# A change to a kernel

A Trainium2 kernel in raw Bass. Each change is traced through the code before it is run; then its result is given, and at the end why.

## The inputs

From the reference program:

~~~python
kernel_name = 'mk_lm_tower_d1_tok_ids512_r4_09cfe0'
~~~

The reference program's inputs, by name, type and shape:

~~~text
x: int32 [16, 256]
L0_tok_W: float32 [128, 50257]
L0_tok_b: float32 [128]
L0_attn_omega: float32 [128]
L0_attn_log_gamma: float32 [128]
L0_attn_dt: float32 []
L0_attn_W_psi: float32 [256, 128]
L0_attn_b_psi: float32 [256]
L0_attn_W_phi: float32 [256, 128]
L0_attn_b_phi: float32 [256]
L0_attn_W_bs: float32 [128, 128]
L0_attn_b_bs: float32 [128]
L0_attn_W_btx: float32 [128, 128]
L0_attn_b_btx: float32 [128]
L0_attn_W_bth: float32 [128, 256]
L0_attn_b_bth: float32 [128]
L0_attn_w_gate: float32 [1, 128]
L0_attn_b_gate: float32 [1]
L0_attn_tau: float32 [1]
L0_attn_beta: float32 [1]
L0_attn_mimo_w: float32 [16, 8, 8]
L0_attn_band_idx: int32 [4, 32]
L0_ffn_Ws: float32 [128, 8]
L0_ffn_bs: float32 [8]
L0_ffn_W1: float32 [8, 128, 512]
L0_ffn_b1: float32 [8, 512]
L0_ffn_W2: float32 [8, 512, 128]
L0_ffn_b2: float32 [8, 128]
~~~

## The kernel

This version passes the check below. Parts that the changes do not touch are left out, as marked.

~~~python
from contextlib import ExitStack
import numpy as np
import concourse.bass as bass
from concourse import mybir
ALU = mybir.AluOpType
ACT = mybir.ActivationFunctionType
AX = mybir.AxisListType
F32 = mybir.dt.float32
I32 = mybir.dt.int32
P = 128
BATCH, SEQ, D = 16, 256, 128
T = BATCH * SEQ
TILES = T // P
GT = 4
GN = GT * P
GB = GN // SEQ
G = T // GN
BANDS = 4
BW = D // BANDS
E = 8
F = 512
FC = F // P
REGION = T + P
DUMMY = E * REGION
SLOTS = TILES + E
RC = D + 4
LN_EPS = 1e-5
NORM_EPS2 = 1e-24
TWO_PI = 2.0 * np.pi
PI_A = 6.28125
PI_B = float(np.float32(TWO_PI - PI_A))
PI_C = float(TWO_PI - PI_A - PI_B)
ROUND = 12582912.0
W_PSI, W_PHI, W_BS, W_BTX, W_BTH, W_GATE, W_MIMO, W_PHIN = 0, 2, 4, 5, 6, 8, 9, 10
NW = 12
(C_BPSI, C_BPHI, C_BBS, C_BBTX, C_BBTH, C_OMEGA, C_LGAM, C_DT, C_BGATE, C_TAU, C_BETA) = (0, 2, 4, 5, 6, 7, 8, 9, 10, 11, 12)
NC = 13
K_ADT, K_NR, K_R, K_NBG, K_BT, K_TINV, K_BETA, K_RL, K_T = range(9)
def lm_tower(nc, ids, emb, emb_b, wcat, vecs, band, gate_ws, gate_bs, w1, b1, w2, b2, out):
    sorted_rows = nc.dram_tensor("sorted_rows", [DUMMY + P, RC], F32, kind="Internal").ap()
    out_rows = out.rearrange("b l d -> (b l) d")
    with ExitStack() as ctx:
        def sb(name, shape, dt=F32):
            return ctx.enter_context(nc.sbuf_tensor(name, shape, dt))
        def sem(name):
            return ctx.enter_context(nc.semaphore(name))
        bank = [ctx.enter_context(nc.psum_tensor(f"bank{i}", [P, 512], F32)) for i in range(8)]
        idx = sb("idx", [P, TILES], I32)
        embb = sb("embb", [P, D])
        W = sb("W", [P, NW, P])
# ... lines 51 to 54 left out
        gbs = sb("gbs", [P, E])
        w1s = sb("w1s", [P, E, F])
        w2s = sb("w2s", [P, E, FC * D])
        b1s = sb("b1s", [P, E, F])
        b2s = sb("b2s", [P, E, D])
        kv = sb("kv", [P, 9])
        ident = sb("ident", [P, P])
        upper = sb("upper", [P, P])
        ones = sb("ones", [P, P])
        iota_p = sb("iota_p", [P, 1])
        iota_t = sb("iota_t", [P, SEQ])
        tab = sb("tab", [P, 3, SEQ])
        decay = sb("decay", [P, 2 * GB, SEQ])
        selz = sb("selz", [P, 3, 3 * BANDS])
        sel5 = sb("sel5", [P, BANDS + 1])
        selT = sb("selT", [3 * BANDS, 2, P])
        mimoC = sb("mimoC", [3 * BANDS, P])
        wq = sb("wq", [P, 2, BANDS + 1])
        bq = sb("bq", [P, 2, BANDS])
        bphib = sb("bphib", [P, 2, P])
        tokid = sb("tokid", [P, TILES])
        expb = sb("expb", [P, E])
        eights = sb("eights", [P, E])
        padrow = sb("padrow", [P, RC])
        rows_buf = sb("rows_buf", [P, SLOTS * RC])
        feat = rows_buf[:, 0:TILES * D].rearrange("p (a b) -> p a b", b=D)
        xr = rows_buf[:, :].rearrange("p (a b) -> p a b", b=RC)
# ... lines 82 to 85 left out
        xn = sb("xn", [P, GT, D])
        xT = sb("xT", [P, 4, GN])
        rot = sb("rot", [P, 4, GN])
        ang = rot[:, 0, :].rearrange("p (a t) -> p a t", a=2)
        psi = sb("psi", [P, 2, 2, GN])
        gate = sb("gate", [P, 2, GN])
        sp_a = sb("sp_a", [P, 2, GN])
        sp_m = sb("sp_m", [P, 2, GN])
        sp_l = sb("sp_l", [P, 2, GN])
        ga = sb("ga", [P, GN])
        wg = sb("wg", [P, GN])
        u = sb("u", [P, 2, GN])
        g_s = sb("g_s", [P, 2, GN])
        hprev = sb("hprev", [P, 2 * GB, SEQ + 1])
        hpad = sb("hpad", [P, 2 * GB, SEQ + 2])
        fir = sb("fir", [P, 2, GN])
        rnd = fir[:, :, 0:SEQ]
        H = sb("H", [P, 3, 2, GN])
        hsq = sb("hsq", [P, 2, GN])
        xp = sb("xp", [P, 4, GN])
        NSTAT = 10
        st = sb("st", [P, GT, NSTAT, BANDS + 1])
        bt_ = sb("bnd_t", [P, 20, GT, 2, BANDS])
        t12 = sb("t12", [P, GT, 3 * BANDS])
        t12T = sb("t12T", [3 * BANDS, GN])
        e4 = sb("e4", [P, 2, GT, BANDS])
        lns = sb("lns", [P, 2, GT])
        uu = sb("uu", [P, 2, GN])
        row = sb("row", [P, 2, GT, RC])
        hf = sb("hf", [P, GT, D])
        bnd = sb("bnd", [P, GT, 6])
        mvd = sb("mvd", [P, GT, 2])
        ds_ = sb("ds_", [P, 4, GT])
        x2 = sb("x2", [P, GT, D])
        x2T = sb("x2T", [P, GN])
        lg = sb("lg", [P, GT, E])
        lt = sb("lt", [P, 4, GT, E])
        ex = sb("ex", [P, GT, E])
        oh = sb("oh", [P, GT, E])
        lm = sb("lm", [P, 4, GT])
        pos = sb("pos", [P, 3, GT, E])
        posi = sb("posi", [P, 2, GT], I32)
        base = sb("base", [P, 2, E])
        mp = sb("mp", [P, 8, E])
        mcmp = fir[:, 0, 0:E * TILES].rearrange("p (a b) -> p a b", b=TILES)
        mcmp2 = fir[:, 1, 0:SLOTS * E].rearrange("p (a b) -> p a b", b=E)
        mt = sb("mt", [P, 7, SLOTS])
        iota_s = sb("iota_s", [P, SLOTS])
# ... lines 134 to 136 left out
                           for r in range(2) for c in (0, 2 * P))
        tick = sb("tick", [P, 1])
        yid = sb("yid", [P, 2, 1], I32)
        names = (
            "idx_in embb_in setup_in weights_in gathered0 gathered1 "
            "pads_made consts_made angles_made lgam_exp decay_log tables_made sel_made sel_turned setup_made "
            "z_stats z_factors xn_made xn_turned xT_made "
            "psi_proj psi_read gate_proj gate_exp gate_made bs_proj bs_read sp1_made w1_made hprev_made "
            "bth_proj bth_read sp2_made w2_made H_made hsq_made phi_proj prod_made "
            "stats_sum stats_copied logits4 exps4 sum4 lnsum4 log4 soft4 t12_made t12_turned t12_copied spread uu_made mixed "
            "h2_stats x2_made x2_turned x2T_made router_logits logits_read shifted8 exps8 onehot_made "
            "ranks_made pos_made scattered0 scattered1 "
            "plan_made padded rows_in0 rows_in1 rows_in2 rows_in3 rows_in4 rows_in5 rows_in6 rows_in7 "
            "y2_made y2_turned y2T_made hidden hidden_b hidden_g hidden_turned hT_made y_sum y_made "
            "put0 put1 put_ticks y_steps rows_ready "
            "pool_steps act_steps dve_steps f_act_steps").split()
        S = {n: sem(n) for n in names}
        class Steps:
            def __init__(self, eng, name):
                self.eng, self.sem, self.n = eng, S[name], 0
            def go(self, ins):
                self.n += 1
                ins.then_inc(self.sem, 1)
            def wait(self):
                self.eng.wait_ge(self.sem, self.n)
            def __call__(self, ins):
                self.go(ins)
                self.wait()
        def wait(eng, name, n):
            if n > 0:
                eng.wait_ge(S[name], min(n, G))
        def bc(ap, axis, shape):
            return ap.unsqueeze(axis).broadcast_to(shape)
        def rsqrt(step, eng, y, v, t):
            step(eng.tensor_scalar(y.bitcast(I32), v.bitcast(I32), -0.5, 1597463007.0, ALU.mult, ALU.add))
            for _ in range(3):
                step(eng.tensor_tensor(t, y, y, ALU.mult))
                step(eng.tensor_tensor(t, t, v, ALU.mult))
                step(eng.tensor_scalar(t, t, -0.5, 1.5, ALU.mult, ALU.add))
                step(eng.tensor_tensor(y, y, t, ALU.mult))
        def tiles(buf, g):
            return buf[:, g * GT:(g + 1) * GT]
        def at(buf, i):
            if isinstance(i, int):
                return buf[:, i, :]
            return buf[:, bass.ds(i, 1), :].rearrange("p a b -> p (a b)")
        def expert(eng, t):
            return eng.value_load(plan[0:1, t:t + 1] if isinstance(t, int) else plan[0:1, bass.ds(t, 1)],
                                  min_val=0, max_val=E - 1)
        def pipeline(eng, stages):
            first, last = 6, SLOTS - 2
            def slot(t, k, whole):
                for lead, stage in stages:
                    if whole or 0 <= t + k + lead < SLOTS:
                        stage(t + k + lead, (k + lead) % 2)
# ... lines 192 to 224 left out
            def load(t, k):
                r = sp.value_load(plan[0:1, bass.ds(SLOTS + t, 1)], min_val=0, max_val=DUMMY)
                sp.dma_start(at(xr, t), sorted_rows[bass.ds(r, P), :]).then_inc(S[f"rows_in{k}"], 16)
# ... lines 228 to 240 left out
        def _(pool):
# ... lines 242 to 244 left out
            def gather(g):
                for t in range(g * GT, (g + 1) * GT):
                    pool.indirect_dma_start(
                        out=feat[:, t, :], out_offset=None, in_=emb,
                        in_offset=bass.IndirectOffsetOnAxis(ap=idx[:, t:t + 1], axis=0),
                    ).then_inc(S[f"gathered{g % 2}"], 16)
            gather(0)
            step(pool.memset(padrow[:, :], 0.0))
            pool.memset(padrow[:, D + 3:D + 4], float(T)).then_inc(S["pads_made"], 1)
            kw = dict(allow_small_or_imprecise_dtypes=True)
            step(pool.memset(ones[:, :], 1.0))
            step(pool.memset(ident[:, :], 0.0))
            step(pool.memset(upper[:, :], 1.0))
            step(pool.affine_select(out=ident[:, :], in_=ident[:, :], compare_op=ALU.not_equal, fill=1.0,
                                    base=0, pattern=[[-1, P]], channel_multiplier=1))
            step(pool.affine_select(out=upper[:, :], in_=upper[:, :], compare_op=ALU.is_gt, fill=0.0,
                                    base=0, pattern=[[1, P]], channel_multiplier=-1))
            step(pool.iota(iota_p[:, :], pattern=[[0, 1]], base=0, channel_multiplier=1, **kw))
            step(pool.iota(iota_t[:, :], pattern=[[1, SEQ]], base=0, channel_multiplier=0, **kw))
            step(pool.iota(iota_s[:, :], pattern=[[1, SLOTS]], base=0, channel_multiplier=0, **kw))
            step(pool.iota(tokid[:, :], pattern=[[P, TILES]], base=0, channel_multiplier=1, **kw))
            step(pool.iota(expb[:, :], pattern=[[REGION, E]], base=0, channel_multiplier=0, **kw))
            step(pool.iota(eights[:, :], pattern=[[-1, E]], base=E, channel_multiplier=0, **kw))
            step(pool.memset(hprev[:, :, :], 0.0))
            step(pool.memset(hpad[:, :, :], 0.0))
            step(pool.memset(selz[:, :, :], 0.0))
            step(pool.memset(sel5[:, :], 1.0))
            step(pool.memset(decay[:, :, :], 1.0))
            step(pool.memset(decay[:, :, 0:1], 0.0))
            pool.memset(base[:, 0, :], 0.0).then_inc(S["consts_made"], 1)
            gather(1)
            def z_factors(g):
                p = g % 2
                pool.wait_ge(S["z_stats"], g + 1)
                if g >= 2:
                    pool.wait_ge(S["xn_made"], g - 1)
# ... lines 281 to 292 left out
            B = lambda k: bt_[:, k, :, :, :]
# ... lines 294 to 297 left out
            def bands_a(g):
                pool.wait_ge(S["stats_copied"], g + 1)
                if g == 0:
                    pool.wait_ge(S["setup_made"], 1)
                s1, s2, x12, x34, q = (st[:, :, 2 * k:2 * k + 2, 0:BANDS] for k in range(5))
                v, t2 = v2(1), v2(3)
                step(ts(m, st[:, :, 0:2, BANDS], 1.0 / D, 0.0, ALU.mult, ALU.add))
                step(ts(v, st[:, :, 2:4, BANDS], 1.0 / D, 0.0, ALU.mult, ALU.add))
                step(tt(t2, m, m, ALU.mult))
                step(tt(v, v, t2, ALU.subtract))
# ... lines 308 to 310 left out
                Q = B(5)
# ... lines 312 to 343 left out
                tt(e4[:, 0, :, :], ab, mx[:, :, 2:3].broadcast_to([P, GT, BANDS]), ALU.subtract)\
                    .then_inc(S["logits4"], 1)
            def bands_b(g):
                pool.wait_ge(S["exps4"], g + 1)
                ex4, sm, ck, fn, mf = e4[:, 1, :, :], v4(18), v4(13), B(12), B(10)
                step(tt(sm[:, :, 0:2], ex4[:, :, 0:2], ex4[:, :, 2:4], ALU.add))
                tt(lns[:, 0, :], sm[:, :, 0], sm[:, :, 1], ALU.add).then_inc(S["sum4"], 1)
                pool.wait_ge(S["lnsum4"], g + 1)
                tt(e4[:, 0, :, :], e4[:, 0, :, :], bc(lns[:, 1, :], 2, [P, GT, BANDS]), ALU.subtract)\
                    .then_inc(S["log4"], 1)
                pool.wait_ge(S["soft4"], g + 1)
                step(ts(ck, ex4, float(BANDS) / BW, None, ALU.mult))
                step(tt(fn, al, bc(ck, 2, full), ALU.mult))
# ... lines 357 to 360 left out
                if g >= 1:
                    pool.wait_ge(S["t12_turned"], g)
                step(ts(t12[:, :, 0:BANDS], fn[:, :, 0, :], 1.0, 0.0, ALU.mult, ALU.add))
                step(ts(t12[:, :, BANDS:2 * BANDS], fn[:, :, 1, :], -1.0, 0.0, ALU.mult, ALU.add))
                tt(t12[:, :, 2 * BANDS:], mf[:, :, 1, :], mf[:, :, 0, :], ALU.subtract).then_inc(S["t12_made"], 1)
            def scatter(g):
                p = g % 2
                pool.wait_ge(S["pos_made"], g + 1)
                for j in range(GT):
                    pool.indirect_dma_start(
                        out=sorted_rows, out_offset=bass.IndirectOffsetOnAxis(ap=posi[:, p, j:j + 1], axis=0),
                        in_=row[:, p, j, :], in_offset=None,
                    ).then_inc(S[f"scattered{p}"], 16)
            def next_gather(g):
                pool.wait_ge(S[f"gathered{g % 2}"], 16 * GT * (g // 2))
                gather(g)
# ... lines 377 to 392 left out
            def put(t, k):
                if not (isinstance(t, int) and t == 0):
                    pool.wait_ge(S["put_ticks"], t)
                pool.wait_ge(S["y_made"], t + 1)
                tt(tick[:, :], ones[:, 0:1], ones[:, 0:1], ALU.mult).then_inc(S["put_ticks"], 1)
                pool.indirect_dma_start(
                    out=out_rows, out_offset=bass.IndirectOffsetOnAxis(ap=yid[:, k, :], axis=0),
                    in_=yo[:, k, :], in_offset=None, bounds_check=T - 1, oob_is_err=False,
                ).then_inc(S[f"put{k}"], 16)
            for k in range(2):
# ... lines 403 to 407 left out
        def _(act):
            A = act.activation
# ... lines 410 to 414 left out
            act.wait_ge(S["angles_made"], 1)
            A(tab[:, 0:2, :], ang[:, :, :], ACT.Sin).then_inc(S["tables_made"], 1)
            A(tab[:, 2, :], ang[:, 0, :], ACT.Sin).then_inc(S["tables_made"], 1)
            def xT_copy(g):
                act.wait_ge(S["xn_turned"], g + 1)
                wait(act, "stats_sum", g - 3)
                A(xT[:, g % 4, :], bank[6][:, :], ACT.Copy).then_inc(S["xT_made"], 1)
            def gate_exp(g):
                act.wait_ge(S["gate_proj"], g + 1)
                if g == 0:
                    act.wait_ge(S["setup_made"], 1)
                A(ga[:, :], bank[2][:, :], ACT.Exp, bias=kv[:, K_NBG:K_NBG + 1], scale=-1.0)\
                    .then_inc(S["gate_exp"], 1)
            def gate_rest(g):
                p = g % 2
                act.wait_ge(S["gate_exp"], g + 1)
                if g >= 2:
                    act.wait_ge(S["w2_made"], g - 1)
                step(A(gate[:, p, :], ga[:, :], ACT.Ln, bias=1.0))
                A(gate[:, p, :], gate[:, p, :], ACT.Exp, scale=-1.0).then_inc(S["gate_made"], 1)
            def softplus(g, k, proj, read, used, done, x, bias):
                act.wait_ge(S[proj], g + 1)
                if g >= 1:
                    act.wait_ge(S[used], g)
                step.go(A(sp_m[:, k, :], x[:, :], ACT.Relu, bias=bias))
                A(sp_a[:, k, :], x[:, :], ACT.Abs, bias=bias).then_inc(S[read], 1)
                act.wait_ge(S[read], g + 1)
                step(A(sp_a[:, k, :], sp_a[:, k, :], ACT.Exp, scale=-1.0))
                A(sp_l[:, k, :], sp_a[:, k, :], ACT.Ln, bias=1.0).then_inc(S[done], 1)
            def exps4(g):
                act.wait_ge(S["logits4"], g + 1)
                A(e4[:, 1, :, :], e4[:, 0, :, :], ACT.Exp).then_inc(S["exps4"], 1)
                act.wait_ge(S["sum4"], g + 1)
                A(lns[:, 1, :], lns[:, 0, :], ACT.Ln).then_inc(S["lnsum4"], 1)
                act.wait_ge(S["log4"], g + 1)
                A(e4[:, 1, :, :], e4[:, 0, :, :], ACT.Exp).then_inc(S["soft4"], 1)
            xT_copy(0)
            xT_copy(1)
            for i in range(G + 5):
                if 0 <= i - 3 < G:
                    act.wait_ge(S["t12_turned"], i - 2)
                    wait(act, "mixed", i - 3)
                    A(t12T[:, :], bank[7][0:3 * BANDS, :], ACT.Copy).then_inc(S["t12_copied"], 1)
                if 0 <= i - 1 < G:
                    softplus(i - 1, 1, "bth_proj", "bth_read", "w2_made", "sp2_made", bank[6], kv[:, K_BT:K_BT + 1])
                if 0 <= i < G:
                    gate_exp(i)
                if 0 <= i - 4 < G:
                    act.wait_ge(S["shifted8"], i - 3)
                    A(ex[:, :, :], lt[:, 0, :, :], ACT.Exp).then_inc(S["exps8"], 1)
                if 0 <= i < G:
                    gate_rest(i)
                    softplus(i, 0, "bs_proj", "bs_read", "w1_made", "sp1_made", bank[3], vec[:, C_BBS:C_BBS + 1])
                if 0 <= i - 2 < G:
                    exps4(i - 2)
                if 0 <= i - 1 < G:
                    g = i - 1
                    act.wait_ge(S["H_made"], g + 1)
                    wait(act, "stats_sum", g)
                    A(hsq[:, :, :], H[:, g % 3, :, :], ACT.Square).then_inc(S["hsq_made"], 1)
                if 0 <= i - 3 < G:
                    g = i - 3
                    act.wait_ge(S["x2_turned"], g + 1)
                    wait(act, "router_logits", g)
                    A(x2T[:, :], bank[3][:, :], ACT.Copy).then_inc(S["x2T_made"], 1)
                if 0 <= i - 1 < G:
                    g = i - 1
                    act.wait_ge(S["stats_sum"], g + 1)
                    wait(act, "logits4", g)
                    A(st[:, :, :, :].rearrange("p a b c -> p (a b c)"),
                      bank[7][:, 0:GT * NSTAT * (BANDS + 1)], ACT.Copy).then_inc(S["stats_copied"], 1)
                if i + 2 < G:
                    xT_copy(i + 2)
            def gelu(t, k):
                act.wait_ge(S["hidden_b"], t + 1)
                if not (isinstance(t, int) and t < 2):
                    act.wait_ge(S["hidden_turned"], t - 1)
                A(hg[:, k, :], hb[:, k, :], ACT.Gelu).then_inc(S["hidden_g"], 1)
            def hT_copy(t, k):
                act.wait_ge(S["hidden_turned"], t + 1)
                if not (isinstance(t, int) and t < 2):
                    act.wait_ge(S["y_sum"], t - 1)
                A(hT[:, k, :], bank[4 + k][:, :], ACT.Copy).then_inc(S["hT_made"], 1)
            pipeline(act, ((0, gelu), (-2, hT_copy)))
        @block.tensor
        def _(pe):
            mm = pe.matmul
            pe.wait_ge(S["sel_made"], 1)
            pe.wait_ge(S["setup_in"], 80)
            for s in range(2):
                pe.transpose(bank[0][0:3 * BANDS, s * P:(s + 1) * P], selz[:, s, :], ident[:, :])
            mm(bank[1][0:3 * BANDS, 0:P], selz[:, 2, :], W[:, W_MIMO, :], start=True, stop=True)
            for r in range(2):
                mm(bank[2][:, r * 5:r * 5 + 5], W[:, W_PHIN + r, :], sel5[:, :], start=True, stop=True)
            for r in range(2):
                last = mm(bank[3][:, r * 4:r * 4 + 4], bphib[:, r, :], sel5[:, 0:BANDS], start=True, stop=True)
            last.then_inc(S["sel_turned"], 1)
            def turn(dst, src, done):
                for j in range(GT):
                    last = pe.transpose(dst[:, j * P:(j + 1) * P], src[:, j, :], ident[:, :])
                last.then_inc(S[done], 1)
            def z_turn(g):
                pe.wait_ge(S["xn_made"], g + 1)
                wait(pe, "xT_made", g)
                wait(pe, "bth_read", g - 2)
                turn(bank[6], xn, "xn_turned")
            def psi_project(g):
                pe.wait_ge(S["xT_made"], g + 1)
                wait(pe, "psi_read", g)
                for r in range(2):
                    last = mm(bank[r][:, :], W[:, W_PSI + r, :], xT[:, g % 4, :], start=True, stop=True)
                last.then_inc(S["psi_proj"], 1)
# ... lines 527 to 530 left out
            for i in range(G + 5):
                if 0 <= i - 3 < G:
                    pe.wait_ge(S["t12_made"], i - 2)
                    wait(pe, "stats_copied", i - 1)
                    wait(pe, "pos_made", i - 4)
                    for j in range(GT):
                        last = pe.transpose(bank[7][0:3 * BANDS, j * P:(j + 1) * P], t12[:, j, :], ident[:, :])
                    last.then_inc(S["t12_turned"], 1)
                if 0 <= i - 1 < G:
                    g = i - 1
                    pe.wait_ge(S["hprev_made"], g + 1)
                    wait(pe, "xT_made", i + 2)
                    mm(bank[6][:, :], W[:, W_BTX, :], xT[:, g % 4, :], start=True, stop=False)
                    for r in range(2):
                        last = mm(bank[6][:, :], W[:, W_BTH + r, :], hprev[:, r * GB:(r + 1) * GB, 0:SEQ],
                                  start=False, stop=(r == 1))
                    last.then_inc(S["bth_proj"], 1)
                if 0 <= i - 3 < G:
                    pe.wait_ge(S["t12_copied"], i - 2)
                    wait(pe, "prod_made", i - 1)
                    for r in range(2):
                        last = mm(bank[4 + r][:, :], selT[:, r, :], t12T[:, :], start=True, stop=True)
                    last.then_inc(S["spread"], 1)
                if 0 <= i - 4 < G:
                    g = i - 4
                    pe.wait_ge(S["x2T_made"], g + 1)
                    wait(pe, "t12_copied", i - 2)
                    wait(pe, "stats_copied", i - 1)
                    wait(pe, "pos_made", g)
                    for j in range(GT):
                        last = mm(bank[7][:, j * E:(j + 1) * E], x2T[:, j * P:(j + 1) * P], gws[:, :],
                                  start=True, stop=True)
                    last.then_inc(S["router_logits"], 1)
                if 0 <= i < G:
                    x = xT[:, i % 4, :]
                    wait(pe, "h2_stats", i - 3)
                    mm(bank[2][:, :], W[:, W_GATE, :], x, start=True, stop=True).then_inc(S["gate_proj"], 1)
                    wait(pe, "x2T_made", i - 3)
                    mm(bank[3][:, :], W[:, W_BS, :], x, start=True, stop=True).then_inc(S["bs_proj"], 1)
                if 0 <= i - 4 < G:
                    pe.wait_ge(S["onehot_made"], i - 3)
                    for j in range(GT + 1):
                        o = bank[7][:, j * E:(j + 1) * E]
                        for s in range(j):
                            last = mm(o, ones[:, :], oh[:, s, :], start=(s == 0), stop=(s == j - 1 and j == GT))
                        if j < GT:
                            last = mm(o, upper[:, :], oh[:, j, :], start=(j == 0), stop=True)
                    last.then_inc(S["ranks_made"], 1)
                if 0 <= i - 3 < G:
                    g = i - 3
                    pe.wait_ge(S["uu_made"], g + 1)
                    wait(pe, "gate_exp", i + 1)
                    wait(pe, "h2_stats", g)
                    for j in range(GT):
                        c = slice(j * P, (j + 1) * P)
                        for r in range(2):
                            mm(bank[2][:, c], uu[:, r, c], W[:, W_MIMO, :], start=(r == 0), stop=False)
                        last = mm(bank[2][:, c], t12T[:, c], mimoC[:, :], start=False, stop=True)
                    last.then_inc(S["mixed"], 1)
                if 0 <= i - 1 < G:
                    g = i - 1
                    wait(pe, "prod_made", g)
                    wait(pe, "uu_made", i - 2)
                    for r in range(2):
                        last = mm(bank[4 + r][:, :], W[:, W_PHI + r, :], xT[:, g % 4, :], start=True, stop=True)
                    last.then_inc(S["phi_proj"], 1)
                if i + 1 < G:
                    psi_project(i + 1)
                if 0 <= i - 1 < G:
                    g = i - 1
                    pe.wait_ge(S["hsq_made"], g + 1)
                    pe.wait_ge(S["prod_made"], g + 1)
                    wait(pe, "stats_copied", g)
                    wait(pe, "t12_copied", i - 2)
                    wait(pe, "pos_made", i - 3)
                    for j in range(GT):
                        c = slice(j * P, (j + 1) * P)
                        srcs = [H[:, g % 3, 0, c], H[:, g % 3, 1, c], hsq[:, 0, c], hsq[:, 1, c]]
                        srcs += [xp[:, k, c] for k in range(4)] + [xT[:, g % 4, c]] * 2
                        for k, s in enumerate(srcs):
                            o = (j * NSTAT + k) * (BANDS + 1)
                            rhs = sel5[:, :] if k < 8 else wq[:, k - 8, :]
                            last = mm(bank[7][:, o:o + BANDS + 1], s, rhs, start=True, stop=True)
                    last.then_inc(S["stats_sum"], 1)
                if 0 <= i - 3 < G:
                    pe.wait_ge(S["x2_made"], i - 2)
                    wait(pe, "bs_read", i + 1)
                    wait(pe, "x2T_made", i - 3)
                    turn(bank[3], x2, "x2_turned")
                if i + 2 < G:
                    z_turn(i + 2)
            pe.wait_ge(S["weights_in"], 64)
            pe.wait_ge(S["plan_made"], 1)
            def x_turn(t, k):
                pe.wait_ge(S["y2_made"], t + 1)
                if not (isinstance(t, int) and t < 2):
                    pe.wait_ge(S["y2T_made"], t - 1)
                pe.transpose(bank[k][:, 0:P], y2[:, k, :], ident[:, :]).then_inc(S["y2_turned"], 1)
            def up(t, k):
                pe.wait_ge(S["y2T_made"], t + 1)
                if not (isinstance(t, int) and t < 2):
                    pe.wait_ge(S["hidden_b"], t - 1)
                e = expert(pe, t)
                mm(bank[2 + k][:, :], y2T[:, k, :], at(w1s, e), start=True, stop=True).then_inc(S["hidden"], 1)
            def h_turn(t, k):
                pe.wait_ge(S["hidden_g"], t + 1)
                if not (isinstance(t, int) and t < 2):
                    pe.wait_ge(S["hT_made"], t - 1)
                for c in range(FC):
                    last = pe.transpose(bank[4 + k][:, c * P:(c + 1) * P], hg[:, k, c * P:(c + 1) * P], ident[:, :])
                last.then_inc(S["hidden_turned"], 1)
            def down(t, k):
                pe.wait_ge(S["hT_made"], t + 1)
                if not (isinstance(t, int) and t < 2):
                    pe.wait_ge(S["y_made"], t - 1)
                e = expert(pe, t)
                for c in range(FC):
                    w = w2s[:, bass.ds(e, 1), c * D:(c + 1) * D].rearrange("p a b -> p (a b)")
                    last = mm(bank[6 + k][:, 0:D], hT[:, k, c * P:(c + 1) * P], w, start=(c == 0), stop=(c == FC - 1))
                last.then_inc(S["y_sum"], 1)
            pipeline(pe, ((1, x_turn), (0, up), (-2, h_turn), (-3, down)))
        @block.vector
        def _(dve):
# ... lines 654 to 671 left out
            step(ts(ang[:, 1, :], iota_t[:, :], kc(K_ADT), col(C_OMEGA), ALU.mult, ALU.mult))
            step.go(cp(ang[:, 0, :], ang[:, 1, :]))
            step.go(ts(rnd[:, 0, :], ang[:, 1, :], 1.0 / TWO_PI, 0.25, ALU.mult, ALU.add))
            step.go(ts(rnd[:, 1, :], ang[:, 1, :], 1.0 / TWO_PI, None, ALU.mult))
# ... lines 676 to 681 left out
            ts(ang[:, :, :], ang[:, :, :], 3.1415925, -3.1415925, ALU.min, ALU.max).then_inc(S["angles_made"], 1)
            step(cp(bandf[:, :], bandi[:, :]))
            step(ts(bandf[:, :], bandf[:, :], iota_p[:, 0:1], None, ALU.is_equal))
            step(dve.tensor_reduce(sel5[:, 0:BANDS], bandf[:, :].rearrange("p (k w) -> p k w", k=BANDS), AX.X, ALU.add))
            for r in range(2):
                step.go(ts(bphib[:, r, :], ones[:, :], col(C_BPHI + r), None, ALU.mult))
            for s in range(3):
                step.go(cp(selz[:, s, s * BANDS:(s + 1) * BANDS], sel5[:, 0:BANDS]))
            step.wait()
            cp(kc(K_T), kc(K_BT)).then_inc(S["sel_made"], 1)
            dve.wait_ge(S["sel_turned"], 1)
            step.go(cp(selT[:, :, :], bank[0][0:3 * BANDS, 0:2 * P].rearrange("p (a b) -> p a b", a=2)))
            step.go(cp(mimoC[:, :], bank[1][0:3 * BANDS, 0:P]))
            step.go(cp(wq[:, :, :], bank[2][:, 0:10].rearrange("p (a b) -> p a b", a=2)))
            step.go(cp(bq[:, :, :], bank[3][:, 0:8].rearrange("p (a b) -> p a b", a=2)))
            dve.wait_ge(S["tables_made"], 3)
            step.wait()
            step(ts(decay[:, :, :], decay[:, :, :], kc(K_R), None, ALU.mult))
            cp(kc(K_T), kc(K_R)).then_inc(S["setup_made"], 1)
            def rsqrt_v(y, v, t):
                step(ts(y.bitcast(I32), v.bitcast(I32), -0.5, 1597463007.0, ALU.mult, ALU.add))
                for _ in range(3):
                    step(tt(t, y, y, ALU.mult))
                    step(stt(t, t, -0.5, v, ALU.mult, ALU.mult))
                    step(stt(y, t, 1.5, y, ALU.add, ALU.mult))
# ... lines 707 to 738 left out
            def cs2(k):
                return bc(tab[:, k:k + 2, :], 2, [P, 2, GB, SEQ])
# ... lines 741 to 754 left out
            def scan(g, k, made, w_made, dst, t0, turned=None):
# ... lines 756 to 769 left out
                step.wait()
                if k == 0 and g >= 1:
                    dve.wait_ge(S["bth_proj"], g)
                for r in range(2):
# ... lines 774 to 778 left out
            def scout(g):
                scan(g, 0, "sp1_made", "w1_made", hprev, 1).then_inc(S["hprev_made"], 1)
            def main_scan(g):
                scan(g, 1, "sp2_made", "w2_made", hpad, 2)
                step.wait()
                tap = lambda k: hpad[:, :, 2 - k:2 - k + SEQ]
                f4 = fir[:, :, :].rearrange("p r (b t) -> p (r b) t", b=GB)
                h4 = H[:, g % 3, :, :].rearrange("p r (b t) -> p (r b) t", b=GB)
                step(stt(f4, tap(1), 4.0, tap(0), ALU.mult, ALU.add))
                if g >= 3:
                    dve.wait_ge(S["stats_sum"], g - 2)
                tt(h4, f4, tap(2), ALU.add).then_inc(S["H_made"], 1)
            def products(g):
                dve.wait_ge(S["H_made"], g + 1)
                dve.wait_ge(S["phi_proj"], g + 1)
                if g >= 1:
                    dve.wait_ge(S["stats_sum"], g)
                for k, (hr, pr) in enumerate(((0, 0), (1, 1), (0, 1), (1, 0))):
                    last = stt(xp[:, k, :], bank[4 + pr][:, :], col(C_BPHI + pr), H[:, g % 3, hr, :], ALU.add, ALU.mult)
                    if k < 3:
                        step.go(last)
                last.then_inc(S["prod_made"], 1)
            def weigh(g):
                dve.wait_ge(S["spread"], g + 1)
                if g >= 1:
                    dve.wait_ge(S["mixed"], g)
                step.go(tt(uu[:, 0, :], H[:, g % 3, 0, :], bank[4][:, :], ALU.mult))
                tt(uu[:, 1, :], H[:, g % 3, 1, :], bank[5][:, :], ALU.mult).then_inc(S["uu_made"], 1)
            def residual(g):
                p = g % 2
                dve.wait_ge(S["mixed"], g + 1)
                if g >= 2:
                    dve.wait_ge(S[f"scattered{p}"], 16 * GT * (g // 2))
                h2 = row[:, p, :, 0:D]
                step(tt(h2, tiles(feat, g), bank[2][:, :].rearrange("p (a b) -> p a b", a=GT), ALU.add))
                for j in range(GT):
                    step.go(dve.bn_stats(bnd[:, j, :], h2[:, j, :]))
                step.wait()
                for j in range(GT):
                    last = dve.bn_aggr(mvd[:, j, :], bnd[:, j, :])
                    if j < GT - 1:
                        step.go(last)
                    else:
                        last.then_inc(S["h2_stats"], 1)
                dve.wait_ge(S["h2_stats"], g + 1)
                v, y, t = (ds_[:, k, :] for k in range(3))
                step(ts(v, mvd[:, :, 1], LN_EPS, None, ALU.add))
                rsqrt_v(y, v, t)
                step.go(cp(row[:, p, :, D:D + 1], y.unsqueeze(2)))
                step.go(cp(row[:, p, :, D + 3:D + 4], tiles(tokid, g).unsqueeze(2)))
                step(stt(row[:, p, :, D + 1:D + 2], mvd[:, :, 0:1], -1.0, y.unsqueeze(2), ALU.mult, ALU.mult))
            def x2_rows(g):
                p = g % 2
                if g >= 1:
                    dve.wait_ge(S["x2_turned"], g)
                for j in range(GT):
                    last = ts(x2[:, j, :], row[:, p, j, 0:D], row[:, p, j, D:D + 1], row[:, p, j, D + 1:D + 2],
                              ALU.mult, ALU.add)
                    if j < GT - 1:
                        step.go(last)
                last.then_inc(S["x2_made"], 1)
            def route(g):
# ... lines 841 to 850 left out
                step(dve.tensor_reduce(lm[:, 1, :], first, AX.X, ALU.max))
                tt(oh[:, :, :], first, bc(lm[:, 1, :], 2, e3), ALU.is_equal).then_inc(S["onehot_made"], 1)
            def place(g):
                p = g % 2
# ... lines 855 to 866 left out
                step(dve.tensor_reduce(lm[:, 3, :], b, AX.X, ALU.add))
                cp(posi[:, p, :], lm[:, 3, :]).then_inc(S["pos_made"], 1)
            z_stats(0)
            z_stats(1)
# ... lines 871 to 922 left out
            step.wait()
            cp(plan[:, 2 * SLOTS:], mp[:, 5, :]).then_inc(S["plan_made"], 1)
            dve.wait_ge(S["plan_made"], 1)
            dve.wait_ge(S["weights_in"], 64)
            def f_in(t, k):
                dve.wait_ge(S["rows_ready"], t + 1)
                if not (isinstance(t, int) and t < 2):
                    dve.wait_ge(S["y2_turned"], t - 1)
                ts(y2[:, k, :], at(xr, t)[:, 0:D], at(xr, t)[:, D:D + 1], at(xr, t)[:, D + 1:D + 2], ALU.mult, ALU.add)\
                    .then_inc(S["y2_made"], 1)
            def f_turned(t, k):
                dve.wait_ge(S["y2_turned"], t + 1)
                if not (isinstance(t, int) and t < 2):
                    dve.wait_ge(S["hidden"], t - 1)
                cp(y2T[:, k, :], bank[k][:, 0:P]).then_inc(S["y2T_made"], 1)
            def f_bias(t, k):
                dve.wait_ge(S["hidden"], t + 1)
                if not (isinstance(t, int) and t < 2):
                    dve.wait_ge(S["hidden_g"], t - 1)
                e = expert(dve, t)
                tt(hb[:, k, :], bank[2 + k][:, :], at(b1s, e), ALU.add).then_inc(S["hidden_b"], 1)
            def f_out(t, k):
                dve.wait_ge(S["y_sum"], t + 1)
                if not (isinstance(t, int) and t < 2):
                    dve.wait_ge(S[f"put{k}"], 8 * (t - k))
                e = expert(dve, t)
                tt(yb[:, k, :], bank[6 + k][:, 0:D], at(b2s, e), ALU.add).then_inc(S["y_steps"], 1)
                cp(yid[:, k, :], at(xr, t)[:, D + 3:D + 4]).then_inc(S["y_steps"], 1)
                dve.wait_ge(S["y_steps"], 2 * t + 2)
                stt(yo[:, k, :], yb[:, k, :], at(xr, t)[:, D + 2:D + 3], at(xr, t)[:, 0:D], ALU.mult, ALU.add)\
                    .then_inc(S["y_made"], 1)
            pipeline(dve, ((2, f_in), (1, f_turned), (0, f_bias), (-3, f_out)))
def kernel(x, L0_tok_W, L0_tok_b, L0_attn_omega, L0_attn_log_gamma, L0_attn_dt, L0_attn_W_psi, L0_attn_b_psi,
# ... lines 956 to 993 left out
    args = [nc.dram_tensor(f"in_{k}", a.shape, mybir.dt.from_np(a.dtype), kind="ExternalInput").ap()
            for k, a in arrays.items()]
    out = nc.dram_tensor("out", (BATCH, SEQ, D), F32, kind="ExternalOutput").ap()
# ... lines 997 to 1000 left out
~~~

## The check

Each version is built for the chip and then run in the instruction-level simulator with its race detector on. The run must end, and the outputs must be finite and agree with the reference within bounds. A version can fail by a data race, a semaphore race, a deadlock, NaN or inf, wrong values, a read of memory that it has not written, or a refusal by the build. The simulator fills memory that was never written with NaN and refuses most reads of bytes that still belong to an earlier tile. The race detector takes semaphore waits and drains, with what follows from them, as order. Queue order serves between TensorE's matmuls and transposes, except in the row-tile case below; on another engine it does not order a compute instruction's write after an earlier compute instruction's read, whatever the distance. It also counts as data races, when nothing orders them, two engines on one PSUM bank and 32-partition quadrant, reads included; two matmuls from different row tiles of one tiling mode into one bank and quadrant; and two Pool instructions in which different Q7 cores both read or both write the same 16 partitions, the cores being counted from each operand's start partition. A wait on an engine's compute instruction covers its earlier compute instructions. Most reads of SBUF or PSUM bytes last written under another tensor's name are refused, padding included.

## Change 1, to the kernel above

~~~diff
--- before.py
+++ after.py
@@ -7,6 +7,7 @@
 AX = mybir.AxisListType
 F32 = mybir.dt.float32
 I32 = mybir.dt.int32
+BF16 = mybir.dt.bfloat16
 P = 128
 BATCH, SEQ, D = 16, 256, 128
 T = BATCH * SEQ
@@ -31,6 +32,9 @@
 PI_B = float(np.float32(TWO_PI - PI_A))
 PI_C = float(TWO_PI - PI_A - PI_B)
 ROUND = 12582912.0
+NSUM_W = BANDS + 1
+NPROD = 8
+NROW = (NPROD + 2) * NSUM_W
 W_PSI, W_PHI, W_BS, W_BTX, W_BTH, W_GATE, W_MIMO, W_PHIN = 0, 2, 4, 5, 6, 8, 9, 10
 NW = 12
 (C_BPSI, C_BPHI, C_BBS, C_BBTX, C_BBTH, C_OMEGA, C_LGAM, C_DT, C_BGATE, C_TAU, C_BETA) = (0, 2, 4, 5, 6, 7, 8, 9, 10, 11, 12)
@@ -61,15 +65,18 @@
         ident = sb("ident", [P, P])
         upper = sb("upper", [P, P])
         ones = sb("ones", [P, P])
+        upper16 = sb("upper16", [P, P], BF16)
+        ones16 = sb("ones16", [P, P], BF16)
         iota_p = sb("iota_p", [P, 1])
         iota_t = sb("iota_t", [P, SEQ])
         tab = sb("tab", [P, 3, SEQ])
         decay = sb("decay", [P, 2 * GB, SEQ])
         selz = sb("selz", [P, 3, 3 * BANDS])
-        sel5 = sb("sel5", [P, BANDS + 1])
+        selw = sb("selw", [P, 2 * NROW - NSUM_W])
+        sel5 = selw[:, NROW - NSUM_W:NROW]
         selT = sb("selT", [3 * BANDS, 2, P])
         mimoC = sb("mimoC", [3 * BANDS, P])
-        wq = sb("wq", [P, 2, BANDS + 1])
+        wq = sb("wq", [P, NROW])
         bq = sb("bq", [P, 2, BANDS])
         bphib = sb("bphib", [P, 2, P])
         tokid = sb("tokid", [P, TILES])
@@ -103,16 +110,15 @@
         H = sb("H", [P, 3, 2, GN])
         hsq = sb("hsq", [P, 2, GN])
         xp = sb("xp", [P, 4, GN])
-        NSTAT = 10
-        st = sb("st", [P, GT, NSTAT, BANDS + 1])
+        st = sb("st", [P, GT, NPROD + 2, NSUM_W])
+        turned = sb("turned", [NROW, GN])
         bt_ = sb("bnd_t", [P, 20, GT, 2, BANDS])
         t12 = sb("t12", [P, GT, 3 * BANDS])
-        t12T = sb("t12T", [3 * BANDS, GN])
+        t12T = turned[0:3 * BANDS, :]
         e4 = sb("e4", [P, 2, GT, BANDS])
         lns = sb("lns", [P, 2, GT])
         uu = sb("uu", [P, 2, GN])
         row = sb("row", [P, 2, GT, RC])
-        hf = sb("hf", [P, GT, D])
         bnd = sb("bnd", [P, GT, 6])
         mvd = sb("mvd", [P, GT, 2])
         ds_ = sb("ds_", [P, 4, GT])
@@ -121,7 +127,7 @@
         lg = sb("lg", [P, GT, E])
         lt = sb("lt", [P, 4, GT, E])
         ex = sb("ex", [P, GT, E])
-        oh = sb("oh", [P, GT, E])
+        oh = sb("oh", [P, GT, E], BF16)
         lm = sb("lm", [P, 4, GT])
         pos = sb("pos", [P, 3, GT, E])
         posi = sb("posi", [P, 2, GT], I32)
@@ -143,7 +149,7 @@
             "z_stats z_factors xn_made xn_turned xT_made "
             "psi_proj psi_read gate_proj gate_exp gate_made bs_proj bs_read sp1_made w1_made hprev_made "
             "bth_proj bth_read sp2_made w2_made H_made hsq_made phi_proj prod_made "
-            "stats_sum stats_copied logits4 exps4 sum4 lnsum4 log4 soft4 t12_made t12_turned t12_copied spread uu_made mixed "
+            "stats_sum sums_copied stats_turned stats_copied logits4 exps4 sum4 lnsum4 log4 soft4 t12_made t12_turned t12_copied spread uu_made mixed mixed_copied mixed_turned "
             "h2_stats x2_made x2_turned x2T_made router_logits logits_read shifted8 exps8 onehot_made "
             "ranks_made pos_made scattered0 scattered1 "
             "plan_made padded rows_in0 rows_in1 rows_in2 rows_in3 rows_in4 rows_in5 rows_in6 rows_in7 "
@@ -259,6 +265,8 @@
                                     base=0, pattern=[[-1, P]], channel_multiplier=1))
             step(pool.affine_select(out=upper[:, :], in_=upper[:, :], compare_op=ALU.is_gt, fill=0.0,
                                     base=0, pattern=[[1, P]], channel_multiplier=-1))
+            step(pool.tensor_copy(upper16[:, :], upper[:, :]))
+            step(pool.tensor_copy(ones16[:, :], ones[:, :]))
             step(pool.iota(iota_p[:, :], pattern=[[0, 1]], base=0, channel_multiplier=1, **kw))
             step(pool.iota(iota_t[:, :], pattern=[[1, SEQ]], base=0, channel_multiplier=0, **kw))
             step(pool.iota(iota_s[:, :], pattern=[[1, SLOTS]], base=0, channel_multiplier=0, **kw))
@@ -268,7 +276,9 @@
             step(pool.memset(hprev[:, :, :], 0.0))
             step(pool.memset(hpad[:, :, :], 0.0))
             step(pool.memset(selz[:, :, :], 0.0))
-            step(pool.memset(sel5[:, :], 1.0))
+            step(pool.memset(selw[:, :], 0.0))
+            step(pool.memset(wq[:, :], 0.0))
+            step(pool.memset(sel5[:, BANDS:], 1.0))
             step(pool.memset(decay[:, :, :], 1.0))
             step(pool.memset(decay[:, :, 0:1], 0.0))
             pool.memset(base[:, 0, :], 0.0).then_inc(S["consts_made"], 1)
@@ -421,6 +431,7 @@
                 A(xT[:, g % 4, :], bank[6][:, :], ACT.Copy).then_inc(S["xT_made"], 1)
             def gate_exp(g):
                 act.wait_ge(S["gate_proj"], g + 1)
+                wait(act, "mixed_turned", g - 3)
                 if g == 0:
                     act.wait_ge(S["setup_made"], 1)
                 A(ga[:, :], bank[2][:, :], ACT.Exp, bias=kv[:, K_NBG:K_NBG + 1], scale=-1.0)\
@@ -454,6 +465,7 @@
                 if 0 <= i - 3 < G:
                     act.wait_ge(S["t12_turned"], i - 2)
                     wait(act, "mixed", i - 3)
+                    wait(act, "stats_turned", i - 1)
                     A(t12T[:, :], bank[7][0:3 * BANDS, :], ACT.Copy).then_inc(S["t12_copied"], 1)
                 if 0 <= i - 1 < G:
                     softplus(i - 1, 1, "bth_proj", "bth_read", "w2_made", "sp2_made", bank[6], kv[:, K_BT:K_BT + 1])
@@ -465,6 +477,9 @@
                 if 0 <= i < G:
                     gate_rest(i)
                     softplus(i, 0, "bs_proj", "bs_read", "w1_made", "sp1_made", bank[3], vec[:, C_BBS:C_BBS + 1])
+                if 0 <= i - 3 < G:
+                    act.wait_ge(S["mixed"], i - 2)
+                    A(ga[:, :], bank[2][:, :], ACT.Copy).then_inc(S["mixed_copied"], 1)
                 if 0 <= i - 2 < G:
                     exps4(i - 2)
                 if 0 <= i - 1 < G:
@@ -480,9 +495,11 @@
                 if 0 <= i - 1 < G:
                     g = i - 1
                     act.wait_ge(S["stats_sum"], g + 1)
+                    A(turned[:, :], bank[7][0:NROW, :], ACT.Copy).then_inc(S["sums_copied"], 1)
+                    act.wait_ge(S["stats_turned"], g + 1)
                     wait(act, "logits4", g)
-                    A(st[:, :, :, :].rearrange("p a b c -> p (a b c)"),
-                      bank[7][:, 0:GT * NSTAT * (BANDS + 1)], ACT.Copy).then_inc(S["stats_copied"], 1)
+                    A(st[:, :, :, :].rearrange("p a b c -> p (a b c)"), bank[7][:, 0:GT * NROW], ACT.Copy)\
+                        .then_inc(S["stats_copied"], 1)
                 if i + 2 < G:
                     xT_copy(i + 2)
             def gelu(t, k):
@@ -572,21 +589,18 @@
                     for j in range(GT + 1):
                         o = bank[7][:, j * E:(j + 1) * E]
                         for s in range(j):
-                            last = mm(o, ones[:, :], oh[:, s, :], start=(s == 0), stop=(s == j - 1 and j == GT))
+                            last = mm(o, ones16[:, :], oh[:, s, :], start=(s == 0), stop=(s == j - 1 and j == GT))
                         if j < GT:
-                            last = mm(o, upper[:, :], oh[:, j, :], start=(j == 0), stop=True)
+                            last = mm(o, upper16[:, :], oh[:, j, :], start=(j == 0), stop=True)
                     last.then_inc(S["ranks_made"], 1)
                 if 0 <= i - 3 < G:
                     g = i - 3
                     pe.wait_ge(S["uu_made"], g + 1)
                     wait(pe, "gate_exp", i + 1)
                     wait(pe, "h2_stats", g)
-                    for j in range(GT):
-                        c = slice(j * P, (j + 1) * P)
-                        for r in range(2):
-                            mm(bank[2][:, c], uu[:, r, c], W[:, W_MIMO, :], start=(r == 0), stop=False)
-                        last = mm(bank[2][:, c], t12T[:, c], mimoC[:, :], start=False, stop=True)
-                    last.then_inc(S["mixed"], 1)
+                    for r in range(2):
+                        mm(bank[2][:, :], W[:, W_MIMO, :], uu[:, r, :], start=(r == 0), stop=False)
+                    mm(bank[2][:, :], mimoC[:, :], t12T[:, :], start=False, stop=True).then_inc(S["mixed"], 1)
                 if 0 <= i - 1 < G:
                     g = i - 1
                     wait(pe, "prod_made", g)
@@ -594,24 +608,36 @@
                     for r in range(2):
                         last = mm(bank[4 + r][:, :], W[:, W_PHI + r, :], xT[:, g % 4, :], start=True, stop=True)
                     last.then_inc(S["phi_proj"], 1)
+                if 0 <= i - 3 < G:
+                    pe.wait_ge(S["mixed_copied"], i - 2)
+                    for j in range(GT):
+                        c = slice(j * P, (j + 1) * P)
+                        last = pe.transpose(bank[2][:, c], ga[:, c], ident[:, :])
+                    last.then_inc(S["mixed_turned"], 1)
                 if i + 1 < G:
                     psi_project(i + 1)
                 if 0 <= i - 1 < G:
                     g = i - 1
-                    pe.wait_ge(S["hsq_made"], g + 1)
-                    pe.wait_ge(S["prod_made"], g + 1)
+                    pe.wait_ge(S["H_made"], g + 1)
                     wait(pe, "stats_copied", g)
                     wait(pe, "t12_copied", i - 2)
                     wait(pe, "pos_made", i - 3)
+                    mm(bank[7][0:NROW, :], wq[:, :], xT[:, g % 4, :], start=True, stop=False)
+                    for k in range(2):
+                        o = NROW - NSUM_W * (k + 1)
+                        mm(bank[7][0:NROW, :], selw[:, o:o + NROW], H[:, g % 3, k, :], start=False, stop=False)
+                    pe.wait_ge(S["hsq_made"], g + 1)
+                    pe.wait_ge(S["prod_made"], g + 1)
+                    srcs = [hsq[:, 0, :], hsq[:, 1, :], xp[:, 0, :], xp[:, 1, :], xp[:, 2, :], xp[:, 3, :]]
+                    for k, x in enumerate(srcs):
+                        o = NROW - NSUM_W * (k + 3)
+                        last = mm(bank[7][0:NROW, :], selw[:, o:o + NROW], x, start=False, stop=(k == len(srcs) - 1))
+                    last.then_inc(S["stats_sum"], 1)
+                    pe.wait_ge(S["sums_copied"], g + 1)
                     for j in range(GT):
-                        c = slice(j * P, (j + 1) * P)
-                        srcs = [H[:, g % 3, 0, c], H[:, g % 3, 1, c], hsq[:, 0, c], hsq[:, 1, c]]
-                        srcs += [xp[:, k, c] for k in range(4)] + [xT[:, g % 4, c]] * 2
-                        for k, s in enumerate(srcs):
-                            o = (j * NSTAT + k) * (BANDS + 1)
-                            rhs = sel5[:, :] if k < 8 else wq[:, k - 8, :]
-                            last = mm(bank[7][:, o:o + BANDS + 1], s, rhs, start=True, stop=True)
-                    last.then_inc(S["stats_sum"], 1)
+                        last = pe.transpose(bank[7][:, j * NROW:(j + 1) * NROW], turned[:, j * P:(j + 1) * P],
+                                            ident[0:NROW, 0:NROW])
+                    last.then_inc(S["stats_turned"], 1)
                 if 0 <= i - 3 < G:
                     pe.wait_ge(S["x2_made"], i - 2)
                     wait(pe, "bs_read", i + 1)
@@ -692,7 +718,7 @@
             dve.wait_ge(S["sel_turned"], 1)
             step.go(cp(selT[:, :, :], bank[0][0:3 * BANDS, 0:2 * P].rearrange("p (a b) -> p a b", a=2)))
             step.go(cp(mimoC[:, :], bank[1][0:3 * BANDS, 0:P]))
-            step.go(cp(wq[:, :, :], bank[2][:, 0:10].rearrange("p (a b) -> p a b", a=2)))
+            step.go(cp(wq[:, NPROD * NSUM_W:], bank[2][:, 0:10]))
             step.go(cp(bq[:, :, :], bank[3][:, 0:8].rearrange("p (a b) -> p a b", a=2)))
             dve.wait_ge(S["tables_made"], 3)
             step.wait()
@@ -806,7 +832,7 @@
                 tt(uu[:, 1, :], H[:, g % 3, 1, :], bank[5][:, :], ALU.mult).then_inc(S["uu_made"], 1)
             def residual(g):
                 p = g % 2
-                dve.wait_ge(S["mixed"], g + 1)
+                dve.wait_ge(S["mixed_turned"], g + 1)
                 if g >= 2:
                     dve.wait_ge(S[f"scattered{p}"], 16 * GT * (g // 2))
                 h2 = row[:, p, :, 0:D]
~~~

### Trace

1. The diff, in order.
   - Constants: NSUM_W=5, NPROD=8, NROW=50; BF16.
   - New SBUF: `upper16`, `ones16` (bf16), `selw` [128,95] with `sel5 = selw[:, 45:50]`, `wq` [128,50], `turned` [50,512], `t12T = turned[0:12]`. `oh` becomes bf16; `hf` goes.
   - Semaphores: `sums_copied`, `stats_turned`, `mixed_copied`, `mixed_turned`.
   - Pool: two copies, and memsets of `selw`, `wq` and the ones column.
   - Act: waits in `gate_exp` and the t12T copy; a bank 2 copy into `ga`; a bank 7 copy into `turned`.
   - PE: bf16 ranks, mixed in transposed form, transposes back, statistics as one accumulation group of 50 rows, then transposes.
   - DVE: the `wq` copy; `residual` waits `mixed_turned`.

2. Setup. Pool fills `selw` with 0, `wq` with 0, then column 49 (`sel5[:, BANDS:]`) with 1.0, each through `step`, before `consts_made`. DVE writes `sel5[:, 0:4]`, columns 45..48, and `wq[:, 40:50]` from bank 2 columns 0..9. Does DVE wait for Pool? It already uses `iota_p`, `ones` and `selz` from the same Pool chain; its wait lies in left-out lines 654 to 671. The new writes stand before `consts_made`, as the old `sel5` memset did.

3. Selector windows. For product k the window starts at o = 50-5(k+1), so `selw` column 45 sits at row 45-o = 5k. k=0: o=45, window 45..94, within 95. Last k=7: o=10, window 10..59, rows 35..39. The wq group fills rows 40..49. Source order H0, H1, hsq0, hsq1, xp0..3, then xT twice matches the old list. Bank rows 0..49 all come from full-width matmuls, with start only on the first.

4. Accumulation across rows 0..49: one group in bank 7, all with the same partitions; the first carries start and no other matmul enters bank 7 meanwhile on the PE queue. M=50 spans two quadrants. Finite zeros in `wq` and `selw` add zero times finite values. Transposing `turned[:, 128j..]` [50,128] against `ident[0:50,0:50]` gives [128,50] at column 50j; 4*50=200 columns, read as `GT*NROW`=200 into `st` [4,10,5]. Layout agrees.

5. Could bank 7 be entered while Act reads it? Before the sums, PE waits `stats_copied` g, `t12_copied` i-2, `pos_made` i-3. After the sums it waits `sums_copied` g+1 before the transposes write the bank. Act reads `st` after `stats_turned`. The next t12 turn waits `stats_copied` i-1 at iteration i, that is group i-2, the last one written in iteration i-1. For i=3: `stats_copied`≥2, group 1. Ordered.

6. `turned` aliases `t12T`. Act writes t12T at i after `mixed` i-3 and `stats_turned` i-1; at that time groups up to i-2 have been turned, i-1 of them. The sums copy at i writes `turned` while `spread` and `mixed` of group i-3 read t12T on PE. Is it ordered? The copy waits `stats_sum` g+1, issued on PE after spread and mixed in the same iteration; matmuls complete in order per the Trainium skill's TensorE page. Closed. For i≥G+1 no sums copy runs. Act write after Act write of `turned`: t12_copied at i, then sums copy at i; the copy's `stats_sum` wait follows PE's `t12_copied` wait, so it is ordered. The next t12T write waits `stats_turned`, which follows `sums_copied`.

7. Mixed, transposed. Old: out[token,d] = sum uu[k,token] W[k,d]. New: lhsT=W, rhs=uu gives [d, token]; mimoC [12,128] with t12T [12,512] likewise. Act copies bank 2 to `ga`, PE transposes each block to [token, d]. `residual` reads it as [P, GT, D]. Correct.

8. `ga` sharing. Act at i: gate_exp(i) writes `ga`, gate_rest(i) reads it, then the mixed copy overwrites. Is the read-then-write on Act ordered, since queue order alone does not serve? gate_rest's Ln is inside `step(...)`, which waits for its completion. For i≥G no gate read occurs. Successive mixed copies: `ga` at i+1 is written by gate_exp(i+1), which waits `mixed_turned` g-3 with g=i+1, so i-2. `mixed_turned` after iteration i is i-2 (group i-3). Good for i+1<G, the wait being min(n,G).

9. In the tail, i=G=8: no gate_exp. The mixed copy of group 5 at i=8 overwrites `ga`, last read by the PE transposes of group 4 at i=7. Act waits `mixed` ≥6, which PE issues at i=8 after those transposes, and PE completes in order; a wait on an instruction covers its earlier ones. Act's own earlier write is covered too: PE waited `mixed_copied`. So i=8..10 are ordered.

10. Bank 2 reuse. PE at i: gate_proj waits `h2_stats` i-3, that is group i-4 read by `residual` before its stats. Mixed waits `gate_exp` i+1 and `h2_stats` g=i-3. The turn waits `mixed_copied`. DVE reads after `mixed_turned`. Does `h2_stats` still follow the bank read? The tensor_tensor is `step`ped before bn_stats. Yes.

11. Deadlock at i. PE order: t12 turn, bth, spread, router, gate/bs, ranks, mixed, phi, mixed turn (needs `mixed_copied`), psi, sums, turns, x2, z_turn. Act order: t12 copy, softplus1(i-1), gate_exp(i), exps8, gate_rest, softplus0, mixed copy (needs `mixed` i-2), exps4(i-2), hsq(i-1), x2T, sums copy, st copy, xT_copy.
   Does mixed depend on an Act item after the mixed copy? Mixed needs `uu_made` i-2, which needs spread and DVE; spread needs `t12_copied` (earlier). DVE's own order is left out (871 to 922). The ranks need `onehot_made` i-3, which needs `router_logits`, earlier on PE. softplus0 waits `bs_proj` (PE before mixed) and `w1_made` of i-1. Act now blocks on `mixed` before exps4(i-2) and hsq(i-1). Would DVE place weigh(i-3) after something needing those? hsq needs only `H_made`.

12. That DVE question more closely. `mixed` waits `uu_made` i-2 and `h2_stats` i-3. In the old code, PE phi_proj(i-1) followed mixed, and sums(i-1) followed; DVE products(i-1) need phi_proj, so weigh(i-3) had to precede products(i-1). exps4(i-2) feeds Pool's bands, then t12 of i-2, used at i+1. weigh(i-3) needs nothing of that. PE's mixed turn precedes sums; `residual` waits it, and x2_turned follows later on PE, so residual could precede or follow products(i-1). If products(i-1) came before residual, phi is before the turn on PE: satisfied. Psi(i+1) after the turn needs Act's mixed copy, whose predecessor softplus0(i) waits `bs_proj` and `w1_made` i; `w1_made` for group i-1 belongs to an earlier scan. gate_rest(i) waits `w2_made` i-1, group i-2. gate_exp wait is met in step 8.

13. Sums copy: PE's stats wait `hsq_made`, Act's hsq precedes the copy; x2T precedes the sums copy on Act and waits `x2_turned` g+1=i-2.

14. Correcting the order question in step 13: on Act, x2T(i-3) stands before the sums copy of i, and waits `x2_turned` i-2. On PE, turn(bank[3], x2) of group i-3 stands after the statistics, whose turns now wait `sums_copied` g+1=i. Run i=3, g=2: PE waits `sums_copied`≥3 before reaching x2_turned; Act waits `x2_turned`≥1 before the copy that brings `sums_copied` to 3. Does any earlier x2_turned exist? Its only increment for group 0 is at i=3, after the block. Formerly PE passed the statistics without waiting on Act's later copy, so Act could wait for x2_turned safely. The printed Act hunks leave x2T where it was, before the `i - 1` block. The two queues wait on each other. `sums_copied` at i=1 and 2 reaches 2 only, and no other engine increments either semaphore.

15. bf16 operands: 0/1 values are exact, both matmul operands are bf16, `ones16`/`upper16` precede `consts_made`, sums stay in fp32 PSUM. `is_equal` writes 0/1. place's reads of `oh` are left out.

16. Weighing: data order and layout close. The cycle of step 14 is certain at i=3 on every schedule: Act at `x2_turned`≥1, PE at `sums_copied`≥3. The forecast is a hang.

Verdict before the run: it deadlocks (chance of passing: 4 in 100).

### Result

The version deadlocked.

~~~text
DeadlockException: Deadlock detected!
simulate(): machine quiescent with 27 timeline(s) still parked — deadlock:
  core 0 I-1309: parked on SemWait { wait: SyncWait { sync_type: semaphore, id: 141, ant_name: Some("stats_copied"), wait_mode: sem_ge_imm, wait_value: Some(3), wait_reg: None }, receive_overhead_ns: 35 }
  core 0 I-2519: parked on SemWait { wait: SyncWait { sync_type: semaphore, id: 158, ant_name: Some("x2_turned"), wait_mode: sem_ge_imm, wait_value: Some(1), wait_reg: None }, receive_overhead_ns: 8 }
[cut]
~~~

## Trying a fix

Step 14 found this fault. I-2519, parked on `x2_turned` at 3's wait value 1, is the wait of the activation queue before the `x2T` copy. I-1309, parked on `stats_copied` at 3, likely `bands_a(2)`, starves behind it. The message is cut before any `sums_copied` line. The `x2T` block must follow the statistics copies.

~~~diff
--- before.py
+++ after.py
@@ -488,9 +488,4 @@
                     wait(act, "stats_sum", g)
                     A(hsq[:, :, :], H[:, g % 3, :, :], ACT.Square).then_inc(S["hsq_made"], 1)
-                if 0 <= i - 3 < G:
-                    g = i - 3
-                    act.wait_ge(S["x2_turned"], g + 1)
-                    wait(act, "router_logits", g)
-                    A(x2T[:, :], bank[3][:, :], ACT.Copy).then_inc(S["x2T_made"], 1)
                 if 0 <= i - 1 < G:
                     g = i - 1
@@ -501,4 +496,9 @@
                     A(st[:, :, :, :].rearrange("p a b c -> p (a b c)"), bank[7][:, 0:GT * NROW], ACT.Copy)\
                         .then_inc(S["stats_copied"], 1)
+                if 0 <= i - 3 < G:
+                    g = i - 3
+                    act.wait_ge(S["x2_turned"], g + 1)
+                    wait(act, "router_logits", g)
+                    A(x2T[:, :], bank[3][:, :], ACT.Copy).then_inc(S["x2T_made"], 1)
                 if i + 2 < G:
                     xT_copy(i + 2)
~~~

The activation queue now serves `sums_copied` and `stats_copied` before it waits for `x2_turned`, in the order of the tensor queue. The added wait on `logits4` ahead of `x2T` is already met by `exps4(i - 2)`, and `x2T` is first needed in the next iteration. Each copy keeps its own waits, so bank 3 and `x2T` stay ordered. The risk is a later fault hidden by the hang, in left-out vector code or in the values. Chance of passing: 86 in 100.

The patched version passed the check.

The run confirms that serving the statistics copies before the `x2T` copy cures the hang; it was not run on a chip. Nothing of the change goes. The activation queue gives up only the chance to start `x2T` ahead of the `st` copy, since the tensor queue turns `x2` after the statistics in any case. The words "at 3's wait value 1" in the try are unclear: I-2519 waits for `x2_turned` to reach 1, in trip 3. Naming `bands_a(2)` was a guess that rests partly on left-out Pool lines. No other printed place needs the same mending.

## Why change 1 failed

The code decides it: in-order queues whose semaphore waits form a circle cannot go on. A chip would hang as well; the Trainium skill's page on debugging hangs names unsatisfiable semaphore waits as a cause. Not run on a chip. In the first kernel `x2T` stood in the same place, but of Act's work PE's statistics block waited only for what Act issues before `x2T`.

The trace in hindsight. Step 14 decided it, and its counts hold on recount.

Step 5 has false words: "Act reads `st` after `stats_turned`". Act writes `st` there and reads `bank[7]`; the ordering conclusion stands.

Step 11 says "hsq needs only `H_made`"; the printed code also has `wait(act, "stats_sum", g)` there. For group i-1 that asks for a count of i-1, which PE reaches in its trip i-1, so the step's conclusion stands.

Step 13 listed `x2T` ahead of the sums copy without drawing the cycle, which step 14 then drew.

Steps 2, 11, 12 and 15 rested partly on left-out lines. The patched version keeps the selector windows, the bf16 ranks, the `ga` sharing and the transposed mixing, so its pass settles those doubts for the check: no second hang through DVE's unseen order, and no race or value out of bounds there.

To carry over. When a change makes one engine wait for an instruction on another engine, check in that other engine's program order whether any wait ahead of that instruction needs, directly or through a third engine, something the first engine issues only after the new wait. Where the blocks start at different trips of a loop, include the first trip in which all of them are active.
